# A change to a kernel

A Trainium2 kernel in raw Bass. Each change is traced through the code before it is run; then its result is given, and at the end why.

## The kernel

This version passes the check below. Parts that the changes do not touch are left out, as marked.

~~~python
from contextlib import ExitStack, contextmanager
import concourse.bass as bass
from concourse import mybir
P = 128
BATCH, SEQ, D = 16, 64, 256
TOK = BATCH * SEQ
NT = TOK // P
KC = D // P
BANK = 512
EPS_LN = 1e-5
ALU = mybir.AluOpType
ACT = mybir.ActivationFunctionType
# ... lines 13 to 23 left out
    def take(self, *dims, rows=P, dt=F32):
        n = 1
        for d in dims:
            n *= d
        words = (n + 1) // 2 if dt == BF16 else n
        assert self.at + words <= self.cols, (self.at, words, self.cols)
        ap = self.tensor[0:rows, self.at:self.at + words]
        self.at += words
        if dt not in (F32, F32R):
            ap = ap.bitcast(dt)
        if len(dims) > 1:
            names = "abcde"[:len(dims)]
            ap = ap.rearrange("p (" + " ".join(names) + ") -> p " + " ".join(names),
                              **{c: d for c, d in zip(names[1:], dims[1:])})
        return ap
# ... lines 39 to 55 left out
        self.eng, self.sem, self.n = eng, sem, 0
# ... lines 57 to 65 left out
def bc(ap, dim, n):
    lst = [list(p) for p in ap.ap]
    lst.insert(dim, [0, n])
    return bass.AP(tensor=ap.tensor, offset=ap.offset, ap=lst)
# ... lines 70 to 92 left out
def layernorm(k, eps=EPS_LN):
    nc, x, h, hT, ps = k.nc, k.x, k.h, k.hT, k.ps
    stats, mv, std, rstd = k.nstats, k.nmv, k.nstd, k.nrstd
# ... lines 96 to 146 left out
def norm_scale(k, s, act, i, grouped=False):
    nc = k.nc
    act.wait_ge(s["n_shift"], i + 1)
    for j in (2 * i, 2 * i + 1):
        to, of = k.h[:, j, :], k.x[:, j, :]
        if grouped:
            to = to.rearrange("p (g n d) -> p n g d", g=GQA_G, d=GQA_D)
            of = of.rearrange("p (n g d) -> p n g d", g=GQA_G, d=GQA_D)
        nc.scalar.activation(to, of, ACT.Identity, bias=k.nshift[:, j:j + 1],
                             scale=k.nrstd[:, j:j + 1]).then_inc(s["n_normed"], 1)
# ... lines 157 to 182 left out
    d, eng = k.dram, k.nc.sync
# ... lines 184 to 194 left out
GQA_KV, GQA_G, GQA_D = 8, 4, 8
def load_gqa(k, w, sem):
    d, eng = k.dram, k.nc.sync
# ... lines 198 to 200 left out
    for half in range(2):
# ... lines 202 to 206 left out
    for half in range(2):
# ... lines 208 to 210 left out
def stage_gqa(k, w):
    nc, ps, x = k.nc, k.ps, k.x
# ... lines 213 to 222 left out
    scale = float(GQA_D) ** -0.5
# ... lines 224 to 226 left out
    def lift(eng, copy, s, j, half):
        eng.wait_ge(s["topped"], j + 1)
        copy(qa[lows[half], j % 3, :, :, :].rearrange("p b g q -> p b (g q)"), bc(ps[lows[half], 6, 0:D], 1, 2)).then_inc(s["lifted"], 1)
# ... lines 230 to 235 left out
    with k.stage("masked", "minus", "keyed", "vzero", "vones", "vals", "asked", "queried", "scored", "maxed", "topped", "lifted",
# ... lines 237 to 324 left out
        def _(pool):
# ... lines 326 to 329 left out
            pool.wait_ge(w.sem, w.loaded)
# ... lines 331 to 343 left out
        def _(act):
# ... lines 345 to 350 left out
            def exps(j, b):
# ... lines 352 to 354 left out
                nc.scalar.activation(pT[:, b, :, :].rearrange("p m q -> p (m q)"),
                                     ps[:, 2 + 2 * b:4 + 2 * b, :].rearrange("p a q -> p (a q)"), ACT.Exp,
                                     scale=scale).then_inc(s["expd"], 1)
            query(0)
            for t in range(NT + 1):
# ... lines 360 to 367 left out
                if t == 0:
                    act.wait_ge(w.sem, w.loaded)
                    act.wait_ge(s["vzero"], 1)
                    for g in range(2):
                        r = slice(64 * g, 64 * g + 64)
                        nc.scalar.copy(vb[r, :, :, g, 0:8], w.vt[r, :, :].rearrange("p b (m n d) -> p b m n d", n=2, d=8)[:, :, :, g, :]).then_inc(s["vals"], 1)
# ... lines 374 to 384 left out
        def _(dve):
# ... lines 386 to 403 left out
            dve.wait_ge(w.sem, w.loaded)
            nc.vector.tensor_tensor(mask, bc(w.gmask[:, 0:4], 1, 2), bc(w.gmask[:, 4:8], 1, 2), ALU.add).then_inc(s["masked"], 1)
            dve.wait_ge(s["masked"], 1)
            for rows in (slice(32, 64), slice(96, 128)):
                nc.vector.tensor_copy(mask[rows, :, :].rearrange("p b n -> p (b n)"), k.ident[rows, rows.start:rows.start + 8]).then_inc(s["masked"], 1)
# ... lines 409 to 424 left out
NH, DH = 16, 64
# ... lines 426 to 439 left out
def attend(k, block, s, t, key_rows, q_of, q_hooks, scale, causal=None, turn_banks=(2, 3), turned=True, lag=2):
    nc, ps, x = k.nc, k.ps, k.x
    @block.tensor
    def _(pe):
        def scores(h):
# ... lines 445 to 451 left out
            for b in range(BATCH):
                tok, at = b * SEQ, (b // 2) * SEQ
                last = nc.tensor.matmul(ps[64 * (b % 2):64 * (b % 2) + 64, 4 + hh, at:at + SEQ],
                                        q_of(h)[:, tok:tok + SEQ], t.kk[r0:r1, tok:tok + SEQ],
                                        start=causal is None, stop=True, skip_group_check=causal is not None,
                                        tile_position=(r0, 64 * (b % 2)))
# ... lines 458 to 506 left out
    def _(act):
        def copy_context(u, hh):
            act.wait_ge(s["pv"], u + 1)
            for jj in range(2):
                dst = t.ctxT[64 * hh:64 * hh + 64, u, :].rearrange("p (a j b q) -> p a j b q", j=2, b=2, q=SEQ)[:, :, jj]
                src = ps[64 * jj:64 * jj + 64, 6:8, :].rearrange("p c (a b e q) -> p (c a) b e q", a=2, b=2, e=2)[:, :, :, hh]
                nc.scalar.copy(dst, src).then_inc(s["ctx"], 1)
        for h in range(NH + lag + 5):
# ... lines 515 to 521 left out
            if lag + 2 <= h < NH + lag + 2:
# ... lines 523 to 526 left out
                nc.scalar.copy(t.pT[:, (g // 2) % 2, g % 2, :, :].rearrange("p a b -> p (a b)"), ps[:, turn_banks[g % 2], :]).then_inc(s["copied"], 1)
            if lag <= h < NH + lag:
                g = h - lag
                act.wait_ge(s["centred"], g + 1)
                nc.scalar.activation(t.pr[:, g % 3, :, :], t.pr[:, g % 3, :, :], ACT.Exp, scale=scale).then_inc(s["expd"], 1)
# ... lines 532 to 577 left out
def load_latent_cross(k, w, sem, L):
    d, eng = k.dram, k.nc.sync
# ... lines 580 to 594 left out
    else:
        w.kcq = r.take(NH, 192)
        of = d["const_rope192"]
        for e in range(2):
            eng.dma_start(w.table[64 * e:64 * e + 64, :, 0:2, :], of[0:64]).then_inc(sem, 16)
            for half in range(2):
                rows = slice(64 * half + 32 * e, 64 * half + 32 * e + 32)
                eng.dma_start(w.table[rows, 0, 2, :], of[64:96, 0, half]).then_inc(sem, 16)
                eng.dma_start(w.table[rows, 1, 2, :], of[64:96, 1, 1 - half]).then_inc(sem, 16)
# ... lines 604 to 606 left out
        rows = slice(64 * hh, 64 * hh + 64)
# ... lines 608 to 616 left out
def fold_cross(k, w, t, c1, qf):
    nc, ps = k.nc, k.ps
# ... lines 619 to 621 left out
    with k.stage("czero", "vzero", "vals", "c1", "c1s", "pm", "pms", "qf", "qfs", "rope", "dup", "kkT", "kks") as (block, s):
        @block.tensor
        def _(pe):
            pe.wait_ge(w.sem, w.loaded)
            def first_products(g):
                if g >= 2:
                    pe.wait_ge(s["c1s"], g - 1)
                for p in range(2):
                    for tile, apart, at_row, width, first in ((0, 64, 0, 64, 0), (1, 64, 0, 64, 96), (2, 32, 0, 32, 64), (2, 32, 64, 32, 160)):
                        at = (3 * p + tile) * DH
                        for e in range(2):
                            r, to = slice(64 * e, 64 * e + 64), at_row + apart * e
# ... lines 634 to 636 left out
            def output_products(g):
                if g:
                    pe.wait_ge(s["pms"], g)
                for i in range(4):
                    h = 4 * g + i
                    last = nc.tensor.matmul(ps[64 * (h % 2):64 * (h % 2) + 64, 2, (i // 2) * D:(i // 2 + 1) * D],
                                            w.kckv[:, h, :], w.wo[:, h, :], start=True, stop=True,
                                            tile_position=(0, 64 * (h % 2)))
# ... lines 645 to 670 left out
        def _(act):
            for g in range(4):
# ... lines 673 to 675 left out
                for e in range(2):
                    own = slice(64 * e, 64 * e + 64)
                    made = ps[:, 5 * (g % 2) + e, 0:384].rearrange("p (n a d) -> p n a d", n=2, a=3)
                    nc.scalar.copy(c1[own, 2 * g:2 * g + 2, 0:2, own], made[own, :, 0:2, :])
                    for lower in (32 * e, 64 + 32 * e):
                        ins = nc.scalar.copy(c1[lower:lower + 32, 2 * g:2 * g + 2, 2, own], made[lower:lower + 32, :, 2, :])
                ins.then_inc(s["c1s"], 1)
                act.wait_ge(s["pm"], g + 1)
                nc.scalar.copy(t.pm[:, 2 * g:2 * g + 2, :].rearrange("p a d -> p (a d)"), ps[:, 2, :]).then_inc(s["pms"], 1)
        @block.vector
        def _(dve):
            dve.wait_ge(w.sem, w.loaded)
# ... lines 688 to 701 left out
            for h in range(NH):
                dve.wait_ge(s["qf"], h + 1)
                e = h % 2
                made = ps[:, 3 + e, 0:384].rearrange("p (c q) -> p c q", c=2)
                nc.vector.tensor_copy(qf[:, :, h // 2, 0:2, 64 * e:64 * e + 64], made.rearrange("p c (a q) -> p c a q", a=2)[:, :, :, 0:64])
                nc.vector.tensor_copy(qf[:, :, h // 2, 2, :].rearrange("p c (a e q) -> p c a e q", a=2, e=2)[:, :, :, e],
                                      made.rearrange("p c (a q) -> p c a q", a=2)[:, :, :, 64:96]).then_inc(s["qfs"], 1)
# ... lines 709 to 713 left out
def stage_L1_both(k, w):
    nc, ps = k.nc, k.ps
# ... lines 716 to 728 left out
    with k.stage("proj", "tanh", "cut", "scan", "out", "hb", "xh", "xs", "vzero", "vals", "c1", "c1s", "c2", "c2s", "nf", "nfs",
                 "pm", "pms", "rope", "kkT", "kks", *NORM_SEMS) as (block, s):
        @block.tensor
        def _(pe):
# ... lines 733 to 774 left out
            def output_products(g):
                if g:
                    pe.wait_ge(s["pms"], g)
                for i in range(4):
                    h = 4 * g + i
                    last = nc.tensor.matmul(ps[64 * (h % 2):64 * (h % 2) + 64, 2, (i // 2) * D:(i // 2 + 1) * D],
                                            w.kckv[:, h, :], w.wo[:, h, :], start=True, stop=True,
                                            tile_position=(0, 64 * (h % 2)))
                last.then_inc(s["pm"], 1)
            pe.wait_ge(w.sem, w.loaded)
# ... lines 785 to 820 left out
        def _(act):
            def copy_first(g):
# ... lines 823 to 826 left out
                for e in range(2):
                    ins = nc.scalar.copy(cv[:, e], ps[0:96, e, 0:256].rearrange("p (a i d) -> p a i d", a=2, i=2))
                ins.then_inc(s["c1s"], 1)
            def copy_output(g):
                act.wait_ge(s["pm"], g + 1)
                nc.scalar.copy(pm[:, 2 * g:2 * g + 2, :].rearrange("p a d -> p (a d)"), ps[:, 2, :]).then_inc(s["pms"], 1)
            def copy_queries(g):
                act.wait_ge(s["nf"], g + 1)
                nc.scalar.copy(nf[:, :, 4 * g:4 * g + 4, :], ps[:, 4:6, :].rearrange("p c (i d) -> p c i d", d=P)[:, :, :, 0:DH]).then_inc(s["nfs"], 1)
            act.wait_ge(w.sem, w.loaded)
            for g, dst in enumerate((a, b)):
# ... lines 838 to 865 left out
        def _(pool):
            nc.gpsimd.memset(kvt, 0.0).then_inc(s["vzero"], 1)
            pool.wait_ge(w.sem, w.loaded)
# ... lines 869 to 872 left out
        def _(dve):
            def copy_second(g):
# ... lines 875 to 877 left out
                nc.vector.tensor_copy(c2[:, g % 2, :, :], ps[:, 3, :].rearrange("p (i d) -> p i d", d=P)[:, :, 0:DH]).then_inc(s["c2s"], 1)
            dve.wait_ge(w.sem, w.loaded)
            cos, sin = bc(w.rope[:, 0, :], 1, 8), w.rope[:, 1, :]
            for e in range(2):
                o, i = slice(32 * e, 32 * e + 32), slice(32 - 32 * e, 64 - 32 * e)
# ... lines 883 to 889 left out
            for jj in range(2):
                rows = slice(64 * jj, 64 * jj + 64)
# ... lines 892 to 918 left out
    qb = w.region.take(2, TOK)
    with k.stage(*CORE_SEMS) as (block, s):
        def pe_q(pe, h):
# ... lines 922 to 924 left out
            for c in range(KC):
                last = nc.tensor.matmul(ps[:, half, :], nf[:, c, 2 * u:2 * u + 2, :].rearrange("p h d -> p (h d)"),
                                        k.hT[:, c, half * BANK:(half + 1) * BANK], start=c == 0, stop=c == KC - 1)
            last.then_inc(s["q_proj"], 1)
        def act_q(act, h):
# ... lines 930 to 933 left out
            nc.scalar.copy(qb[:, u % 2, half * BANK:(half + 1) * BANK], ps[:, half, :]).then_inc(s["q_ready"], 1)
        attend(k, block, s, t, lambda h: (64 * (h % 2), 64 * (h % 2) + 64),
               lambda h: qb[64 * (h % 2):64 * (h % 2) + 64, (h // 2) % 2, :],
               {"pe": pe_q, "act": act_q, "ready": lambda h: 2 * (h // 2) + 2}, 1.0)
def none(*_):
    pass
def stage_L2_xattn(k, w):
    nc, ps = k.nc, k.ps
# ... lines 942 to 944 left out
    kvt = k.work.take(8, 2, DH)
    c1 = k.work.take(NH // 2, 3, P)
    w.region.at = 2 * 3 * SEQ
    kk = w.region.take(TOK)
# ... lines 949 to 952 left out
    qb = w.region.take(2, TOK)
# ... lines 954 to 960 left out
    with k.stage("cosed", "sined", "roped", *CORE_SEMS) as (block, s):
# ... lines 962 to 981 left out
        def dve_q(dve, v):
# ... lines 983 to 992 left out
            for half in range(2):
                there, here = slice(64 - 64 * half, 128 - 64 * half), slice(64 * half, 64 * half + 64)
                nc.vector.tensor_tensor(by_seq(sn[there, 2, :]), by_seq(seen[here, 2, :]),
                                        bc(w.table[here, 1, 2, :], 1, 4), ALU.mult).then_inc(s["sined"], 1)
        def copy_q(act, v):
# ... lines 998 to 1001 left out
            nc.scalar.copy(qb[:, u % 2, part * D:(part + 1) * D], ps[:, 2, 0:D]).then_inc(s["q_ready"], 1)
        def act_q(act, h):
# ... lines 1004 to 1011 left out
        attend(k, block, s, t, lambda h: (64 * (h % 2), 64 * (h % 2) + 64),
               lambda h: qb[64 * (h % 2):64 * (h % 2) + 64, (h // 2) % 2, :],
               {"pe": lambda pe, h: pe_q(pe, 2 * h), "pe_b": lambda pe, h: pe_q(pe, 2 * h + 1),
                "act": act_q, "act_b": lambda act, h: copy_q(act, 2 * h),
                "dve": lambda dve, h: dve_q(dve, 2 * h), "dve_b": lambda dve, h: dve_q(dve, 2 * h + 1), "ready": lambda h: 4 * (h // 2) + 4,
                "pe_last": lambda pe: narrow(pe, 2 * NH - 1), "act_last": lambda act: copy_q(act, 2 * NH - 1)},
# ... lines 1018 to 1024 stand in the diff
    w.qnT = r.take(NH, 192)
# ... lines 1026 to 1039 stand in the diff
    eng.dma_start(w.vT, d[p + "WvT"]).then_inc(sem, 16)
    eng.dma_start(w.wo, d[p + "Wo"].rearrange("(h p) d -> p h d", p=P)).then_inc(sem, 16)
    eng.dma_start(w.rope, d["const_rope64b"]).then_inc(sem, 16)
    of = d["const_rope64T"]
    eng.dma_start(w.ropeT[:, 0, :], of[:, 0, :]).then_inc(sem, 16)
# ... lines 1045 to 1066 stand in the diff
    with k.stage("sorted", "lat", "sq", "mean", "std", "rstd", "qn", "km", "kvn", "kra", "krb") as (block, s):
        @block.tensor
        def _(pe):
            pe.wait_ge(w.sem, w.loaded)
            for j in range(NT):
                for c in range(KC):
                    last = nc.tensor.matmul(ps[:, j, 0:384], k.hT[:, c, j * P:(j + 1) * P], w.all[:, c, :],
                                            start=c == 0, stop=c == KC - 1)
                last.then_inc(s["lat"], 1)
# ... lines 1076 to 1086 stand in the diff
                act.wait_ge(s["lat"], j + 1)
                if j:
                    act.wait_ge(s["sq"], 2 * j)
                nc.scalar.activation(sq, ps[:, j, 0:192], ACT.Square, accum_out=ss[:, 0, j:j + 1]).then_inc(s["sq"], 1)
                act.wait_ge(s["sq"], 2 * j + 1)
# ... lines 1092 to 1097 stand in the diff
            dve.wait_ge(s["sq"], 2 * NT)
            dve.wait_ge(w.sem, w.loaded)
            krv = kr[:, 0:8, :]
            nc.vector.tensor_tensor(km[:, :, 64:128], ps[:, :, 256:320], bc(w.rope[:, 0, :], 1, NT), ALU.mult).then_inc(s["kra"], 1)
            nc.vector.tensor_tensor(krv, ps[:, :, 320:384], bc(w.rope[:, 1, :], 1, NT), ALU.mult).then_inc(s["kra"], 1)
            dve.wait_ge(s["kra"], 2)
            nc.vector.tensor_tensor(km[:, :, 64:128], km[:, :, 64:128], krv, ALU.add).then_inc(s["krb"], 1)
            for g, n in ((0, 192), (1, 64)):
                nc.vector.tensor_scalar(ss[:, g, :], ss[:, g, :], 1.0 / n, EPS, ALU.mult, ALU.add).then_inc(s["mean"], 1)
            dve.wait_ge(s["std"], 1)
# ... lines 1108 to 1114 stand in the diff
    with k.stage("vzero", "t_qn", "t_km", "c_qn", "c_km", "c_lat", "t_kv", "kvs") as (block, s):
        @block.tensor
        def _(pe):
            for g in range(2):
# ... lines 1119 to 1125 stand in the diff
                last.then_inc(s["t_km"], 1)
            hold(k, 6, 10)
            pe.wait_ge(s["c_qn"], 2)
            pe.wait_ge(s["c_lat"], 2)
            for n in range(8):
                last = nc.tensor.transpose(ps[:, 0, n * DH:(n + 1) * DH], lat[:, n * P:(n + 1) * P], k.ident[0:64, 0:64])
            last.then_inc(s["t_kv"], 1)
        @block.gpsimd
        def _(pool):
            nc.gpsimd.memset(kvt, 0.0).then_inc(s["vzero"], 1)
        @block.vector
        def _(dve):
# ... lines 1138 to 1144 stand in the diff
                nc.vector.tensor_copy(kk[:, g * BANK:(g + 1) * BANK], ps[:, 4 + g, :]).then_inc(s["c_km"], 1)
                for jp in range(2):
                    ins = nc.vector.tensor_copy(
                        lat[:, (2 * g + jp) * 256:(2 * g + jp + 1) * 256].rearrange("p (b j t) -> p b j t", b=2, j=2),
                        ps[0:64, 4 + g, jp * 256:(jp + 1) * 256].rearrange("p (j b t) -> p b j t", j=2, b=2))
                ins.then_inc(s["c_lat"], 1)
            dve.wait_ge(s["t_kv"], 1)
            dve.wait_ge(s["vzero"], 1)
            for jj in range(2):
                rows = slice(64 * jj, 64 * jj + 64)
                nc.vector.tensor_copy(kvt[rows, :, jj, :], ps[rows, 0, :].rearrange("p (n d) -> p n d", d=DH)).then_inc(s["kvs"], 1)
    w.region.at = w.mark
    t = Latent(w.region, w.region, kk, kvt, w.pm, Region(k.h.rearrange("p j d -> p (j d)"), NT * D))
    cs = w.region.take(2, BANK)
    by_seq = lambda ap: ap.rearrange("p (b t) -> p b t", t=SEQ)
# ... lines 1160 to 1178 stand in the diff
            if u >= 2:
                act.wait_ge(s["scored"], 2 * u - 2)
            for e in range(2):
                nc.scalar.copy(qb[0:64, 2 * (u % 2) + e, tok], ps[64 * e:64 * e + 64, 1, :]).then_inc(s["q_top"], 1)
        def dve_q(dve, v):
            dve.wait_ge(s["r_proj"], v + 1)
# ... lines 1185 to 1187 left out
            for to, of in ((slice(0, 64), slice(64, 128)), (slice(64, 128), slice(0, 64))):
                nc.vector.tensor_tensor(by_seq(sn[to, v % 2, :]), by_seq(ps[of, 0, :]), bc(w.ropeT[of, 1, :], 1, 8),
                                        ALU.mult).then_inc(s["sined"], 1)
        @block.gpsimd
        def _(pool):
            for v in range(NH):
                u, tok = place(v)
                pool.wait_ge(s["cosed"], v + 1)
                pool.wait_ge(s["sined"], 2 * v + 2)
                pool.wait_ge(s["q_top"], 2 * v + 2)
                for e in range(2):
                    for half in range(2):
                        made = slice(64 * half + 32 * e, 64 * half + 32 * e + 32)
                        last = nc.gpsimd.tensor_tensor(qb[64 + 32 * half:96 + 32 * half, 2 * (u % 2) + e, tok], cs[made, v % 2, :],
# ... lines 1202 to 1208 stand in the diff
        self.mx, self.eq, self.mr = room.take(NT), room.take(NT, E), room.take(NT)
def pick_first(k, chain, vals, f, sel, picked=None):
    nc = k.nc
    E = vals.shape[-1]
# ... lines 1213 to 1241 left out
    d, eng, r = k.dram, k.nc.sync, w.region
# ... lines 1243 to 1253 left out
def stage_L0_ffn(k, w):
    nc, ps, x, E = k.nc, k.ps, k.x, 8
# ... lines 1256 to 1260 left out
    act1 = r.take(2, KC, TOK)
    combT = r.take(TOK, rows=E)
    h_top, h_rest = k.rounded.take(KC, TOK, dt=F32R), k.rounded.take(KC, TOK, dt=F32R)
    w_top, w_rest = k.rounded.take(2, KC, P, dt=F32R), k.rounded.take(2, KC, P, dt=F32R)
    half_weights = lambda q: w.fc1[:, q // 2, :, (q % 2) * P:(q % 2 + 1) * P]
    with k.stage("h_top", "h_rest", "w_top", "w_rest", "logits", "shifted", "exps", "chain", "comb", "combT", "cT", "h1", "gelu", "y", "acc", "bias", "biased",
# ... lines 1267 to 1270 left out
        def _(pe):
            pe.wait_ge(w.sem, w.loaded)
            route_logits(k, pe, w.gate, E, s["logits"])
            for e in range(E + 1):
                if e < E:
                    for m in range(2):
# ... lines 1277 to 1280 left out
                        for half in range(2):
# ... lines 1282 to 1284 left out
                            for c in range(KC):
                                for part, (a, b) in enumerate(((w_top, h_top), (w_top, h_rest), (w_rest, h_top))):
                                    last = nc.tensor.matmul(ps[:, 2 * m + half, :], a[:, q % 2, c, :],
                                                            b[:, c, half * BANK:(half + 1) * BANK],
                                                            start=c == 0 and part == 0, stop=c == KC - 1 and part == 2)
                            last.then_inc(s["h1"], 1)
                if e == 1:
                    pe.wait_ge(s["comb"], 1)
                    for j in range(NT):
                        last = nc.tensor.transpose(ps[0:E, 5 + j // 4, (j % 4) * P:(j % 4 + 1) * P], comb[:, j, :], k.ident)
# ... lines 1295 to 1322 left out
        def round_weights(act, q):
            nc.scalar.copy(w_top[:, q % 2], half_weights(q)).then_inc(s["w_top"], 1)
        @block.scalar
        def _(act):
            for c in range(KC):
                nc.scalar.copy(h_top[:, c, :], k.hT[:, c, :]).then_inc(s["h_top"], 1)
            act.wait_ge(w.sem, w.loaded)
# ... lines 1330 to 1333 left out
            for e in range(E):
                if e >= 2:
                    act.wait_ge(s["y"], 4 * (e - 1))
                for m in range(2):
                    for half in range(2):
                        act.wait_ge(s["h1"], 4 * e + 2 * m + half + 1)
                        nc.scalar.activation(act1[:, e % 2, m, half * BANK:(half + 1) * BANK], ps[:, 2 * m + half, :], ACT.Gelu,
# ... lines 1341 to 1345 left out
        def _(dve):
# ... lines 1347 to 1350 left out
            dve.wait_ge(w.sem, w.loaded)
# ... lines 1352 to 1382 left out
def load_L1_ffn(k, w, sem):
    d, eng, r = k.dram, k.nc.sync, w.region
    w.g, w.u, w.d = r.take(8, KC, D), r.take(8, KC, D), r.take(8, KC, D)
    w.low = [(r.take(2, D, rows=64), r.take(2, D, rows=64)) for _ in range(3)]
# ... lines 1387 to 1390 left out
    for (a, b), n in zip(w.low, "GUD"):
# ... lines 1392 to 1397 left out
def stage_L1_ffn(k, w):
    import math
    nc, ps, x, E = k.nc, k.ps, k.x, 8
# ... lines 1401 to 1412 left out
    with k.stage("h_top", "h_rest", "w_top", "w_rest", "low", "lowed", "logits", "z", "sig", "dist", "expd", "chain", "gu", "silu", "mid", "y", "acc",
# ... lines 1414 to 1417 left out
        def _(pe):
            pe.wait_ge(w.sem, w.loaded)
            route_logits(k, pe, w.router, E, s["logits"])
            def low_rank(part):
# ... lines 1422 to 1424 left out
                last.then_inc(s["low"], 1)
# ... lines 1426 to 1462 left out
        def _(pool):
            for q in range(2 * E):
                pool.wait_ge(s["w_top"], 2 * q + 2)
                for i, t in enumerate(half_weights(q)):
                    nc.gpsimd.tensor_tensor(w_rest[:, q % 2, i], t, w_top[:, q % 2, i], ALU.subtract).then_inc(s["w_rest"], 1)
        def round_weights(act, q):
            if q == 12:
                act.wait_ge(s["lowed"], 6)
            for i, t in enumerate(half_weights(q)):
                nc.scalar.copy(w_top[:, q % 2, i], t).then_inc(s["w_top"], 1)
        @block.scalar
        def _(act):
            for c in range(KC):
                nc.scalar.copy(h_top[:, c, :], k.hT[:, c, :]).then_inc(s["h_top"], 1)
            act.wait_ge(w.sem, w.loaded)
# ... lines 1478 to 1481 left out
            nc.scalar.activation(wt, dist, ACT.Exp, scale=-1.0 / 0.1).then_inc(s["expd"], 1)
            nc.scalar.activation(fb, dist, ACT.Exp, scale=-1.0 / 0.3).then_inc(s["expd"], 1)
# ... lines 1484 to 1492 left out
        def _(dve):
# ... lines 1494 to 1497 left out
            dve.wait_ge(w.sem, w.loaded)
# ... lines 1499 to 1501 left out
            def add_low(part):
                dve.wait_ge(s["low"], part + 1)
# ... lines 1504 to 1534 left out
            def products(e):
                for i in range(4):
# ... lines 1537 to 1540 left out
                    nc.vector.tensor_tensor(mid[:, e % 2, i // 2, (i % 2) * BANK:(i % 2 + 1) * BANK], sil[:, n % 2, :],
# ... lines 1542 to 1563 left out
def load_L2_ffn(k, w, sem):
    d, eng, r = k.dram, k.nc.sync, w.region
    w.mask = r.take(32, KC, D)
    w.wT, w.router, w.scale = k.fixed.take(KC, D), k.fixed.take(KC, 32), k.fixed.take(D)
# ... lines 1568 to 1570 left out
    eng.dma_start(w.scale, row_on_all(d[p + "scale"])).then_inc(sem, 16)
# ... lines 1572 to 1574 left out
BLOCKS = (TOK - 32) // P + 32
def stage_L2_ffn(k, w):
    nc, ps, x, h, E = k.nc, k.ps, k.x, k.h, 32
    MAGIC = 1.5 * 2 ** 23
    GROUP, LOADS, STORES, TURNED, WEIGHTS = 3, 4, 3, 3, 4
# ... lines 1580 to 1586 left out
    before, every = r.take(P, dt=BF16), r.take(P, dt=BF16)
# ... lines 1588 to 1599 left out
    with k.stage("logits", "shifted", "exps", "chain", "ternary", "masked", "order", "sel", "ranks", "spots", "table",
                 "sent", "slots0", "slots1", "slots2", "slots3", "sorted", "sortedT", "y", "ys", "kept0", "kept1", "kept2",
                 *(f"back{j}" for j in range(NT)), "added", "nope", "noped", "pm", "pms", *NORM_SEMS) as (block, s):
        loaded = lambda g: (s[f"slots{g % LOADS}"], 16 * (g // LOADS + 1))
        kept = lambda g: (s[f"kept{g % STORES}"], 16 * (g // STORES + 1))
        @block.tensor
        def _(pe):
            def turn(b):
                g, n = divmod(b, GROUP)
                if n == 0:
                    pe.wait_ge(*loaded(g))
                if b >= 4:
                    pe.wait_ge(s["sortedT"], b - 3)
                for c in range(KC):
                    last = nc.tensor.transpose(ps[:, b % 4, c * P:(c + 1) * P], slots[:, g % LOADS, n, c * P:(c + 1) * P], k.ident)
                last.then_inc(s["sorted"], 1)
# ... lines 1616 to 1620 left out
                for c in range(KC):
                    last = nc.tensor.matmul(ps[:, 4 + b % 4, 0:D], sortedT[:, b % TURNED, c, :], weight[:, b % WEIGHTS, c, :],
                                            start=c == 0, stop=c == KC - 1)
                last.then_inc(s["y"], 1)
            def fold_nope(g):
# ... lines 1626 to 1635 stand in the diff
                    pe.wait_ge(s["pms"], g - 1)
                for i in range(4):
                    at = 4 * g + i
                    last = nc.tensor.matmul(ps[64 * (at % 2):64 * (at % 2) + 64, g % 2, (i // 2) * D:(i // 2 + 1) * D],
                                            k.next.vT[:, at, :], k.next.wo[:, at, :], start=True, stop=True,
                                            tile_position=(0, 64 * (at % 2)))
                last.then_inc(s["pm"], 1)
            pe.wait_ge(w.sem, w.loaded)
# ... lines 1644 to 1653 left out
            pe.wait_ge(k.next.sem, k.next.loaded)
# ... lines 1655 to 1657 left out
            pe.wait_ge(s["noped"], 4)
# ... lines 1659 to 1668 left out
        def _(act):
            act.wait_ge(s["shifted"], 1)
            nc.scalar.activation(pr, pr, ACT.Exp).then_inc(s["exps"], 1)
            def copy_turned(b):
                act.wait_ge(s["sorted"], b + 1)
                if b >= TURNED:
                    act.wait_ge(s["y"], b - TURNED + 1)
# ... lines 1676 to 1683 stand in the diff
            copy_turned(1)
            for b in range(BLOCKS):
                if b + 2 < BLOCKS:
                    copy_turned(b + 2)
                g, n = divmod(b, GROUP)
# ... lines 1689 to 1691 left out
                nc.scalar.copy(ys[:, g % STORES, n, :], ps[:, 4 + b % 4, 0:D]).then_inc(s["ys"], 1)
            norm_scalar_part(k, s, act, (0, 1))
        @block.sync
        def _(sp):
            def load(g):
                sem, _ = loaded(g)
                if g >= LOADS:
                    sp.wait_ge(s["sorted"], GROUP * (g - LOADS + 1))
# ... lines 1700 to 1728 left out
        def _(dve):
# ... lines 1730 to 1736 left out
            dve.wait_ge(w.sem, w.loaded)
# ... lines 1738 to 1740 left out
            nc.vector.tensor_tensor(w.wT, w.wT, bc(w.scale, 1, KC), ALU.mult).then_inc(s["ternary"], 1)
# ... lines 1742 to 1756 left out
            row = slice(0, 1)
# ... lines 1758 to 1778 left out
def load_L3_ffn(k, w, sem):
    d, eng, r = k.dram, k.nc.sync, w.region
    w.a, w.b, w.router = r.take(KC, BANK), r.take(4, D), r.take(KC, 8)
# ... lines 1782 to 1786 left out
def stage_L3_ffn(k, w):
    nc, ps, x, E, R = k.nc, k.ps, k.x, 8, 64
# ... lines 1789 to 1794 left out
    low, lowT = r.take(2, BANK), r.take(2, BANK)
    with k.stage("logits", "shifted", "exps", "chain", "low", "kept", "turned", "copied", "y", "added") as (block, s):
        @block.tensor
        def _(pe):
            pe.wait_ge(w.sem, w.loaded)
            route_logits(k, pe, w.router, E, s["logits"])
            for i in range(NT + 2):
                if i < NT:
# ... lines 1803 to 1806 left out
                    last.then_inc(s["low"], 1)
                if 1 <= i <= NT:
# ... lines 1809 to 1812 left out
                    for q in range(4):
                        last = nc.tensor.transpose(ps[:, 2 + j % 2, q * P:(q + 1) * P], low[:, j % 2, q * P:(q + 1) * P], k.ident)
# ... lines 1815 to 1824 left out
        def _(act):
            act.wait_ge(s["shifted"], 1)
            nc.scalar.activation(pr, pr, ACT.Exp).then_inc(s["exps"], 1)
            for j in range(NT):
# ... lines 1829 to 1831 left out
                nc.scalar.copy(lowT[:, j % 2, :], ps[:, 2 + j % 2, :]).then_inc(s["copied"], 1)
        @block.vector
        def _(dve):
# ... lines 1835 to 1840 left out
            for j in range(NT + 2):
                if j < NT:
                    dve.wait_ge(s["low"], j + 1)
                    if j >= 2:
                        dve.wait_ge(s["turned"], j - 1)
                    nc.vector.tensor_tensor(low[:, j % 2, :].rearrange("p (e r) -> p e r", r=R),
# ... lines 1847 to 1851 left out
    d, eng, r = k.dram, k.nc.sync, w.region
# ... lines 1853 to 1862 left out
def stage_L2_attn(k, w):
    nc, ps, x = k.nc, k.ps, k.x
    k.work.clear()
    r = w.region
    qT, kexp = r.take(KC, TOK), r.take(KC, 2, TOK)
# ... lines 1868 to 1872 left out
    with k.stage("bk", "qk", "copied", "xb") as (block, s):
        @block.tensor
        def _(pe):
            pe.wait_ge(w.sem, w.loaded)
# ... lines 1877 to 1884 left out
        def _(pool):
            pool.wait_ge(w.sem, w.loaded)
            nc.gpsimd.tensor_tensor(x, x, bc(w.bo, 1, NT), ALU.add).then_inc(s["xb"], 1)
        @block.vector
        def _(dve):
            dve.wait_ge(w.sem, w.loaded)
# ... lines 1891 to 1897 left out
        def _(act):
            act.wait_ge(w.sem, w.loaded)
            act.wait_ge(s["bk"], 2)
            for m in range(2):
                act.wait_ge(s["qk"], m + 3)
                for g in range(2):
                    nc.scalar.activation(kexp[:, m, g, :], ps[:, 4 + 2 * m:6 + 2 * m, :].rearrange("p a b -> p (a b)"), ACT.Identity,
                                         bias=bk[:, g, m:m + 1], scale=w.pmask[:, g:g + 1]).then_inc(s["copied"], 1)
    blank = k.work.take(D)
    with k.stage("v", "vzero", "vals", "scored", "maxed", "centred", "expd", "summed", "recip", "probs", "turned", "copied", "pv",
# ... lines 1908 to 1914 left out
        def _(pe):
# ... lines 1916 to 1947 left out
            def weigh(u):
# ... lines 1949 to 1952 left out
                for b in range(BATCH):
                    last = nc.tensor.matmul(ps[32 * i:32 * i + 32, 4 + b // 8, (b % 8) * SEQ:(b % 8 + 1) * SEQ],
                                            vblk[:, b, u, :, :].rearrange("p g d -> p (g d)"),
                                            pT[:, u % 2, b // 2, 64 * (b % 2):64 * (b % 2) + 64], start=True, stop=True,
                                            tile_position=(0, 32 * i))
# ... lines 1958 to 1980 left out
        def copy_turned(act, u):
# ... lines 1982 to 1984 left out
            for n in range(2):
                nc.scalar.copy(pT[:, u % 2, 4 * n:4 * n + 4, :].rearrange("p a b -> p (a b)"), ps[:, 2 + n, :]).then_inc(s["copied"], 1)
# ... lines 1987 to 1991 left out
        def _(act):
            for u in range(8):
                act.wait_ge(s["centred"], u + 1)
                nc.scalar.activation(pr[:, u % 2, :, :], pr[:, u % 2, :, :], ACT.Exp, scale=0.25).then_inc(s["expd"], 1)
# ... lines 1996 to 2004 left out
        def _(dve):
            dve.wait_ge(s["vzero"], 1)
            for n in range(4):
                dve.wait_ge(s["v"], n + 1)
                for g in range(2):
                    rows = slice(64 * g, 64 * g + 64)
                    ins = nc.vector.tensor_copy(vblk[rows, 4 * n:4 * n + 4, :, g, :],
                                                ps[rows, n, :].rearrange("p (b h d) -> p b h d", b=4, d=16))
                ins.then_inc(s["vals"], 1)
# ... lines 2014 to 2046 left out
    d, eng, r = k.dram, k.nc.sync, w.region
# ... lines 2048 to 2052 left out
    w.rows = r.take(2, NH0)
# ... lines 2054 to 2067 left out
    for half in range(2):
# ... lines 2069 to 2073 left out
def stage_L0_attn(k, w):
    nc, ps, x = k.nc, k.ps, k.x
# ... lines 2076 to 2088 left out
    with k.stage("proj", "conv", "silu", "gate", "gated", "ba", "bac") as (block, s):
        @block.tensor
        def _(pe):
            pe.wait_ge(w.sem, w.loaded)
# ... lines 2093 to 2128 left out
        def _(act):
# ... lines 2130 to 2138 left out
            nc.scalar.copy(decay, ba[:, :, 6:12]).then_inc(s["bac"], 1)
# ... lines 2140 to 2142 left out
    with k.stage("z", "az", "e", "ln", "ea", "g", "sq", "ss", "lns", "rinv", "unit", "vT", "vc", "wn") as (block, s):
        @block.tensor
        def _(pe):
            for n in range(4):
# ... lines 2147 to 2152 left out
                last.then_inc(s["ss"], 1)
# ... lines 2154 to 2164 left out
        def _(act):
            act.wait_ge(s["az"], 1)
            nc.scalar.activation(e, az, ACT.Exp, scale=-1.0).then_inc(s["e"], 1)
# ... lines 2168 to 2171 left out
            for n in (0, 2):
                for m in (n, n + 1):
                    act.wait_ge(s["ss"], m + 1)
# ... lines 2175 to 2178 left out
                for m in (n, n + 1):
                    act.wait_ge(s["lns"], m + 1)
                    nc.scalar.activation(rinv[:, m % 2, :], rinv[:, m % 2, :], ACT.Exp, scale=-0.5).then_inc(s["rinv"], 1)
        @block.vector
        def _(dve):
# ... lines 2184 to 2195 left out
            for n in range(4):
                if n + 2 < 4:
                    dve.wait_ge(s["ss"], n + 1)
# ... lines 2199 to 2208 left out
    k.work.at, r.at = mark
# ... lines 2210 to 2228 left out
    with k.stage(*names) as (block, s):
# ... lines 2230 to 2238 left out
        def _(pe):
# ... lines 2240 to 2247 left out
            def products(h, q, bank):
                n, rows = h // 3, slice(32 * (h % 3), 32 * (h % 3) + 32)
                for j in range(NT):
                    for half, own in enumerate(halves):
                        last = nc.tensor.matmul(ps[own, bank, j * SEQ:(j + 1) * SEQ], qk[rows, 2 + n, tokens(j, half)],
                                                qk[rows, q + n, tokens(j, half)], start=True, stop=True,
                                                tile_position=(32 * (h % 3), SEQ * half))
# ... lines 2255 to 2269 left out
            def first(h, l):
# ... lines 2271 to 2297 left out
            def solve(h):
                pe.wait_ge(s["R"], nth(h, 5, 5))
                for j in range(NT):
                    for half, own in enumerate(halves):
                        last = nc.tensor.matmul(ps[own, 3 * (h % 2), j * DV0:(j + 1) * DV0], Rm[h % 4][own, j, :],
                                                vt[own, j, h * DV0:(h + 1) * DV0], start=True, stop=True,
                                                tile_position=(SEQ * half, SEQ * half))
# ... lines 2305 to 2383 left out
        def _(act):
# ... lines 2385 to 2389 left out
            def copy_w(h, l):
# ... lines 2391 to 2393 left out
                nc.scalar.copy(flat(Wm[h % 2]), ps[:, 3 * (h % 2), :]).then_inc(s["Ws"], 1)
            for h in range(2):
                exps(h)
            for pair in range(3):
# ... lines 2398 to 2403 left out
                for h in (a, b):
# ... lines 2405 to 2407 left out
                    nc.scalar.copy(flat(Um[h % 2]), ps[:, 3 * (h % 2), :]).then_inc(s["Us"], 1)
# ... lines 2409 to 2413 left out
        def _(dve):
# ... lines 2415 to 2440 left out
            for own in halves:
                nc.vector.tensor_copy(eye[own, :], k.ident[own, own]).then_inc(s["eye"], 1)
# ... lines 2443 to 2474 left out
    k.work.at = mark[0] + NT * 384
    sq, oT = r.take(NT, 384), k.work.take(NT, 3, P)
    ss, std = k.work.take(NT, NH0), k.work.take(NT, NH0)
    heads = lambda t: t.rearrange("p j (h d) -> p j h d", d=DV0)
    with k.stage("sq", "ss", "eps", "std", "rstd", "on", "og", "turned", "copied", "y", "added",
                 *NORM_SEMS) as (block, s):
        @block.scalar
        def _(act):
            nc.scalar.activation(sq, o_tm, ACT.Square).then_inc(s["sq"], 1)
            act.wait_ge(s["eps"], 1)
            nc.scalar.activation(std, ss, ACT.Sqrt).then_inc(s["std"], 1)
            for j in range(NT):
                act.wait_ge(s["turned"], j + 1)
                nc.scalar.copy(oT[:, j, :, :].rearrange("p a b -> p (a b)"), ps[:, j % 4, 0:384]).then_inc(s["copied"], 1)
# ... lines 2489 to 2505 left out
        def _(dve):
            dve.wait_ge(s["sq"], 1)
            nc.vector.tensor_reduce(ss.rearrange("p j h -> p (j h)"), sq.rearrange("p j (h d) -> p (j h) d", d=DV0), AX.X, ALU.add).then_inc(s["ss"], 1)
            dve.wait_ge(s["ss"], 1)
            nc.vector.tensor_scalar(ss, ss, 1.0 / DV0, 1e-5, ALU.mult, ALU.add).then_inc(s["eps"], 1)
            dve.wait_ge(s["std"], 1)
            nc.vector.reciprocal(ss, std).then_inc(s["rstd"], 1)
# ... lines 2513 to 2553 left out
def decoder(nc, dram, out):
    with ExitStack() as ctx:
# ... lines 2556 to 2558 left out
        arena = ctx.enter_context(nc.sbuf_tensor("fixed", [P, fixed_cols], F32))
        wreg = [ctx.enter_context(nc.sbuf_tensor(f"weights{i}", [P, W_COLS[i]], F32)) for i in range(2)]
        work_cols = total - fixed_cols - sum(W_COLS)
        k.ps = ctx.enter_context(nc.psum_tensor("ps", [P, 8, BANK], F32))
        fixed = Region(arena, fixed_cols)
        k.fixed = fixed
# ... lines 2565 to 2567 left out
        k.ident = fixed.take(P)
# ... lines 2569 to 2694 left out
~~~

## The check

Each version is built for the chip and then run in the instruction-level simulator with its race detector on. The run must end, and the outputs must be finite and agree with the reference within bounds. A version can fail by a data race, a semaphore race, a deadlock, NaN or inf, wrong values, a read of memory that it has not written, or a refusal by the build. The simulator fills memory that was never written with NaN and refuses most reads of bytes that still belong to an earlier tile.

## Change 1, to the kernel above

~~~diff
--- before.py
+++ after.py
@@ -1018,7 +1018,7 @@
                1.0, turn_banks=(3, 3), lag=3)
 def load_L3_attn(k, w, sem):
     d, eng, r = k.dram, k.nc.sync, w.region
-    w.nope = r.take(2, NH // 2, P, rows=96)
+    w.nope, w.low = r.take(NH // 2, P), r.take(NH // 2, P)
     w.pm = r.take(NH // 2, D)
     w.all = r.take(KC, 384)
     w.mark = r.at
@@ -1026,14 +1026,14 @@
     w.kT = r.take(NH, DH)
     w.vT = r.take(NH, DH)
     w.wo = r.take(NH, D)
-    w.rot = r.take(2, NH, DH, rows=96)
+    w.rot, w.rot_low = r.take(NH, DH), r.take(NH, DH, rows=64)
     w.rope = k.fixed.take(2, DH)
     w.ropeT = k.fixed.take(2, SEQ)
-    w.qw = k.fixed.take(2, rows=96)
+    w.qw = k.fixed.take(2)
     w.kw = k.fixed.take(DH)
     p = "L3_attn_"
-    for a in range(2):
-        eng.dma_start(w.rot[:, a, :, :], d[p + "Wq_rot"][96 * a:96 * a + 96]).then_inc(sem, 16)
+    eng.dma_start(w.rot, d[p + "Wq_rot"][0:P]).then_inc(sem, 16)
+    eng.dma_start(w.rot_low, d[p + "Wq_rot"][P:192]).then_inc(sem, 16)
     eng.dma_start(w.all, d[p + "Wall"].rearrange("(c p) s -> p c s", p=P)).then_inc(sem, 16)
     eng.dma_start(w.qnT, d[p + "Wq_nopeT"]).then_inc(sem, 16)
     eng.dma_start(w.kT, d[p + "WkT"]).then_inc(sem, 16)
@@ -1045,22 +1045,26 @@
     for n in range(4):
         rows = slice(32, 64) if n < 2 else slice(0, 32)
         eng.dma_start(w.ropeT[32 * n:32 * n + 32, 1, :], of[rows, 1, :]).then_inc(sem, 16)
-    eng.dma_start(w.qw, d[p + "q_norm_w"]).then_inc(sem, 16)
+    of = d[p + "q_norm_w"]
+    eng.dma_start(w.qw[0:96, 0:1], of[:, 0:1]).then_inc(sem, 16)
+    eng.dma_start(w.qw[96:P, 0:1], of[0:32, 1:2]).then_inc(sem, 16)
+    for e in range(2):
+        eng.dma_start(w.qw[64 * e:64 * e + 64, 1:2], of[32:96, 1:2]).then_inc(sem, 16)
     eng.dma_start(w.kw, row_on_all(d[p + "kv_norm_w"])).then_inc(sem, 16)
-    return 16 * 15
+    return 16 * 18
 def stage_L3_attn(k, w):
     nc, ps = k.nc, k.ps
     k.work.clear()
     EPS = 1e-6
     kk = k.work.take(TOK)
     kvt = k.work.take(8, 2, DH)
-    qnT = k.work.take(2, TOK, rows=96)
-    rot = k.work.take(2, NH // 2, P, rows=96)
+    qnT = k.work.take(2, TOK)
+    rot = k.work.take(NH // 2, P)
     ss = k.work.take(2, NT)
     rstd = k.work.take(2, NT)
     qb = k.work.take(4, TOK)
     sn = k.work.take(2, BANK)
-    qn = k.h.rearrange("p j d -> p (j d)")[:, 0:NT * 192].rearrange("p (j d) -> p j d", j=NT)
+    qn = k.h
     km = qb[:, 0, :].rearrange("p (j d) -> p j d", j=NT)
     sq = qb[:, 1, 0:192]
     kr = qb[:, 2, :].rearrange("p (a d) -> p a d", d=DH)
@@ -1076,11 +1080,12 @@
         @block.gpsimd
         def _(pool):
             pool.wait_ge(w.sem, w.loaded)
-            to = rot.rearrange("p a u (n e q) -> p a u n e q", n=2, e=2)
-            of = w.rot.rearrange("p a (u e) (n q) -> p a u e n q", e=2, n=2)
-            for e in range(2):
-                for n in range(2):
-                    nc.gpsimd.tensor_copy(to[:, :, :, n, e, :], of[:, :, :, e, n, :]).then_inc(s["sorted"], 1)
+            for made, loaded in ((rot, w.rot), (w.low[0:64], w.rot_low)):
+                to = made.rearrange("p u (n e q) -> p u n e q", n=2, e=2)
+                of = loaded.rearrange("p (u e) (n q) -> p u e n q", e=2, n=2)
+                for e in range(2):
+                    for n in range(2):
+                        nc.gpsimd.tensor_copy(to[:, :, n, e, :], of[:, :, e, n, :]).then_inc(s["sorted"], 1)
         @block.scalar
         def _(act):
             for j in range(NT):
@@ -1092,6 +1097,10 @@
                 nc.scalar.activation(sq[:, 0:64], ps[:, j, 192:256], ACT.Square, accum_out=ss[:, 1, j:j + 1]).then_inc(s["sq"], 1)
             act.wait_ge(s["mean"], 2)
             nc.scalar.activation(rstd, ss, ACT.Sqrt).then_inc(s["std"], 1)
+            act.wait_ge(s["rstd"], 1)
+            for j in range(NT):
+                nc.scalar.activation(qn[:, j, P:D].rearrange("p (e d) -> p e d", e=2), bc(ps[:, j, P:192], 1, 2), ACT.Copy,
+                                     scale=ss[:, 0, j:j + 1]).then_inc(s["qn"], 1)
         @block.vector
         def _(dve):
             dve.wait_ge(s["lat"], NT)
@@ -1108,7 +1117,7 @@
             nc.vector.reciprocal(ss, rstd).then_inc(s["rstd"], 1)
             dve.wait_ge(s["rstd"], 1)
             for j in range(NT):
-                nc.vector.tensor_scalar(qn[:, j, :], ps[:, j, 0:192], ss[:, 0, j:j + 1], None, ALU.mult).then_inc(s["qn"], 1)
+                nc.vector.tensor_scalar(qn[:, j, 0:P], ps[:, j, 0:P], ss[:, 0, j:j + 1], None, ALU.mult).then_inc(s["qn"], 1)
                 nc.vector.scalar_tensor_tensor(km[:, j, 0:64], ps[:, j, 192:256], ss[:, 1, j:j + 1], w.kw,
                                                ALU.mult, ALU.mult).then_inc(s["kvn"], 1)
     lat = qb[0:64, 1, :]
@@ -1119,7 +1128,7 @@
                 for i in range(4):
                     j = 4 * g + i
                     for a in range(2):
-                        last = nc.tensor.transpose(ps[0:96, 2 * g + a, i * P:(i + 1) * P], qn[:, j, 96 * a:96 * a + 96], k.ident)
+                        last = nc.tensor.transpose(ps[:, 2 * g + a, i * P:(i + 1) * P], qn[:, j, a * P:a * P + P], k.ident)
                 last.then_inc(s["t_qn"], 1)
                 for i in range(4):
                     last = nc.tensor.transpose(ps[:, 4 + g, i * P:(i + 1) * P], km[:, 4 * g + i, :], k.ident)
@@ -1138,7 +1147,7 @@
             for g in range(2):
                 dve.wait_ge(s["t_qn"], g + 1)
                 for a in range(2):
-                    ins = nc.vector.tensor_scalar(qnT[:, a, g * BANK:(g + 1) * BANK], ps[0:96, 2 * g + a, :], w.qw[:, a:a + 1], None,
+                    ins = nc.vector.tensor_scalar(qnT[:, a, g * BANK:(g + 1) * BANK], ps[:, 2 * g + a, :], w.qw[:, a:a + 1], None,
                                                   ALU.mult)
                 ins.then_inc(s["c_qn"], 1)
                 dve.wait_ge(s["t_km"], g + 1)
@@ -1160,19 +1169,18 @@
     with k.stage("r_proj", "n_proj", "q_top", "cosed", "sined", *CORE_SEMS) as (block, s):
         def place(v):
             return v // 2, slice((v % 2) * BANK, (v % 2 + 1) * BANK)
-        def projected(pe, v, kind, made):
+        def projected(pe, v):
             u, tok = place(v)
-            for a in range(2):
-                last = nc.tensor.matmul(ps[:, 1 - kind, :], (w.nope, rot)[kind][:, a, u, :], qnT[:, a, tok], start=a == 0, stop=a == 1)
-            last.then_inc(s[made], 1)
-        def rotated_rows(pe, v):
             if v:
                 pe.wait_ge(s["sined"], 2 * v)
-            projected(pe, v, 1, "r_proj")
-        def other_rows(pe, v):
+            nc.tensor.matmul(ps[:, 0, :], rot[:, u, :], qnT[:, 0, tok], start=True, stop=False)
             if v:
                 pe.wait_ge(s["q_top"], 2 * v)
-            projected(pe, v, 0, "n_proj")
+            nc.tensor.matmul(ps[:, 1, :], w.nope[:, u, :], qnT[:, 0, tok], start=True, stop=False)
+            for to, made in ((0, "r_proj"), (1, "n_proj")):
+                rows = slice(64 * to, 64 * to + 64)
+                nc.tensor.matmul(ps[:, to, :], w.low[rows, u, :], qnT[rows, 1, tok], start=False, stop=True,
+                                 tile_position=(64 * to, 0)).then_inc(s[made], 1)
         def act_q(act, v):
             u, tok = place(v)
             act.wait_ge(s["n_proj"], v + 1)
@@ -1202,7 +1210,7 @@
                                                        sn[made, v % 2, :], ALU.add)
                 last.then_inc(s["q_ready"], 1)
         attend(k, block, s, t, lambda h: (0, P), lambda h: qb[:, 2 * ((h // 2) % 2) + h % 2, :],
-               {"pe": rotated_rows, "pe_b": other_rows, "act": none, "act_b": act_q, "dve": dve_q,
+               {"pe": projected, "act": none, "act_b": act_q, "dve": dve_q,
                 "ready": lambda h: 2 * (h // 2) + 2}, 192 ** -0.5, causal=k.causal, turned=False, lag=3)
 class First:
     def __init__(self, room, E):
@@ -1626,10 +1634,10 @@
                 if g >= 2:
                     pe.wait_ge(s["noped"], g - 1)
                 for i in range(4):
-                    for a in range(2):
-                        last = nc.tensor.matmul(ps[0:96, 2 + g % 2, (a * 4 + i) * DH:(a * 4 + i + 1) * DH],
-                                                k.next.qnT[:, 4 * g + i, 96 * a:96 * a + 96], k.next.kT[:, 4 * g + i, :],
-                                                start=True, stop=True)
+                    for a, (first, to) in enumerate(((0, 0), (P, 64))):
+                        last = nc.tensor.matmul(ps[to:P, 2 + g % 2, (a * 4 + i) * DH:(a * 4 + i + 1) * DH],
+                                                k.next.qnT[:, 4 * g + i, first:first + P - to], k.next.kT[:, 4 * g + i, :],
+                                                start=True, stop=True, tile_position=(0, to))
                 last.then_inc(s["nope"], 1)
             def fold_out(g):
                 if g >= 2:
@@ -1676,8 +1684,9 @@
                 nc.scalar.copy(sortedT[:, b % TURNED].rearrange("p c t -> p (c t)"), ps[:, b % 4, 0:KC * P]).then_inc(s["sortedT"], 1)
             for g in range(4):
                 act.wait_ge(s["nope"], g + 1)
-                nc.scalar.copy(k.next.nope[:, :, 2 * g:2 * g + 2, :],
-                               ps[0:96, 2 + g % 2, :].rearrange("p (a i d) -> p a i d", a=2, i=2)).then_inc(s["noped"], 1)
+                for made, rows, half in ((k.next.nope, slice(0, P), 0), (k.next.low, slice(64, P), 1)):
+                    ins = nc.scalar.copy(made[rows, 2 * g:2 * g + 2, :].rearrange("p u d -> p (u d)"), ps[rows, 2 + g % 2, half * D:half * D + D])
+                ins.then_inc(s["noped"], 1)
                 act.wait_ge(s["pm"], g + 1)
                 nc.scalar.copy(k.next.pm[:, 2 * g:2 * g + 2, :].rearrange("p a d -> p (a d)"), ps[:, g % 2, :]).then_inc(s["pms"], 1)
             copy_turned(0)
~~~

### Trace

1. Inventory, in diff order.
- load_L3_attn: `w.nope` becomes two [128, 8, 128] tiles, `w.nope` and `w.low`. `w.rot` becomes [128, 16, 64] plus `w.rot_low` with 64 rows. `w.qw` gets 128 rows. There are three more DMAs, and the return value goes from 15 to 18 increments of 16.
- stage_L3_attn: `qnT` has 128 rows, `rot` is [8, 128], and `qn` is all of `k.h`.
- Pool sorts into `rot` and `w.low[0:64]`, incrementing `sorted`.
- Scalar gets a wait on `rstd` and eight Copy activations that read PSUM bank j columns 128:192. Vector's `qn` op narrows to columns 0:128.
- Transposes use 128 rows in banks 0 to 3, and the `w.qw` multiply follows.
- Projection: two hooks become one. Banks 0 and 1 are used, with row tiles for the low part.
- fold_nope and its copies in stage_L2_ffn: banks 2 and 3, semaphore `noped`.

2. Do the loads and sizes agree? The `nope` pair was 2*8*128 = 2048 columns and is now 1024 + 1024. The `rot` pair was 2*16*64 = 2048 and is now 1024 + 1024, so `w.mark` and later offsets stay. Work shrinks by 1024 columns through `rot`. Two rot DMAs stay two, and one `qw` DMA becomes four, so 15 + 3 = 18 matches `return 16 * 18`.

3. Is `w.qw` right? The old shape means `of[r, a]` is weight 96a + r. Column 0 rows 0:96 take weights 0 to 95, and rows 96:128 take `of[0:32, 1]`, weights 96 to 127. Column 1 takes `of[32:96, 1]`, weights 128 to 191, once in each half. Every row is written before the multiply by `w.qw[:, a:a + 1]`.

4. fold_nope, g = 0, i = 0. For a = 0, `first`=0 and `to`=0: stationary columns 0:128 go to `ps[0:128, 2, 0:64]`. For a = 1, `first`=128 and `to`=64: columns 128:192, 64 wide, go to `ps[64:128, 2, 256:320]` with tile position (0, 64). The widths agree. With i = 3 the last column range is 448:512. Each product has its own `start=True` and nothing accumulates, so clearing the bank's bits costs nothing.

5. The copies read `ps[:, bank, 0:256]` into `nope[:, 2g:2g+2]`, and `ps[64:128, bank, 256:512]` into `low[64:128, 2g:2g+2]`. Head 4g+i lands at u = 2g + i//2, columns 64*(i%2), as before. `noped` still rises by one per g, on the later of two Scalar instructions. The Trainium skill gives Scalar a strict FIFO queue, and PE's waits of g-1 and 4 still count correctly.

6. Pool sorting: `made` (n e q) is 2*2*32 = 128, and `loaded` splits 16 into 8*2 and 64 into 2*32. Both views are [rows, 8, 32] per copy. `w.low[0:64]` comes from Pool and rows 64:128 from the earlier stage, so all 128 rows are filled and disjoint. `sorted` reaches 8 instead of 4; no wait on it is printed.

7. Does the duplicated part of `qn` line up? The output `qn[:, j, 128:256]` viewed as [2, 64] receives columns 128:192 twice. Transpose a = 1 therefore gives `qnT[:, 1]` the same 64 dimensions in rows 0:64 and 64:128. The low matmul at `to`=0 pairs `w.low[0:64]` (rotated) with `qnT[0:64, 1]` in bank 0. At `to`=1 it pairs the nope rows 64:128 with bank 1. Contraction is 128 + 64 = 192. The values agree.

8. Projection order, v = 0: main bank 0, main bank 1, low bank 0 (rows 0:64), low bank 1 (rows 64:128). The two row tiles that may overlap go to different banks. For v = 1 the waits are `sined` 2 and `q_top` 2, which dve_q(0) and act_q(0) give after `r_proj` 1 and `n_proj` 1. For v = 15 they are 30 and 30.

9. Can the `q_top` wait, now in the earlier hook, close a cycle? act_q(v-1) needs `scored` of 2u-2 with u = (v-1)//2: for v = 9 that is 6. These are heads scored in earlier trips. The hook placement inside attend is left out, so no cycle is shown. A dictionary without `pe_b` is also passed by the L1 stage.

10. The Scalar addition. `act.wait_ge(s["rstd"], 1)` is met by Vector's `reciprocal(ss, rstd)`, so `ss` is final and both engines only read it. Sources and destinations are legal: Scalar may read PSUM, and `scale` is a [P, 1] operand. `qn` is incremented by both engines, with no printed wait in this stage.

11. What orders Scalar against Vector on PSUM here? Vector passes `dve.wait_ge(s["rstd"], 1)` on the same increment. At j = 0 it reads `ps[:, 0, 0:P]` and then `ps[:, 0, 192:256]`, while Scalar reads `ps[:, 0, P:192]`. All are bank 0 and all four quadrants. The columns are disjoint, yet the skill's PSUM page says Scalar and Vector on one bank and quadrant collide, reads against reads included.

12. Is there a later wait that separates them? For j = 1 to 7 neither loop waits on the other: Scalar increments `qn`, Vector increments `qn` and `kvn`, and neither is waited on. Each loop walks bank j in the same order from a common release, so overlap at j = 0 is nearly immediate. Before the change, Vector passed `dve.wait_ge(s["sq"], 2 * NT)` before its first PSUM read, and Scalar never read PSUM after its squares in this stage. The edit removes that separation.

13. Destinations: Scalar writes `qn` columns 128:256 and Vector 0:128 of each j, so SBUF holds no overlap. The next stage's transposes come after the block.

14. Weighing: layout, counts, values and accumulation close. The fault left is the unordered pair of Scalar and Vector reads on the same PSUM bank and quadrants, arising on the first trip. Whether the detector treats two reads of disjoint columns as a bank conflict is the open point. By the stated hardware rule it is one, so the forecast is a PSUM bank conflict in the L3 attention latent stage.

Verdict before the run: it fails with a data race (chance of passing: 42 in 100).

### Result

The version was refused by the build.

~~~text
ValueError: Your last dimension for in_L3_attn_q_norm_w ap.ap=[[2, 96]] isn't contiguous! This results in O(n) DMAs for 1 element each. Fix or silence with `dma_start(..., allow_slow_non_contiguous=True)` or `with nc.allow_non_contiguous_dma(reason=...)`, which add [1, 1] padding
  line 2701, in kernel: decoder(nc, dram, out)
  line 2596, in decoder: start_loads(n + 1)
  line 2592, in start_loads: w.loaded = SUBLAYERS[STAGES[n]][0](k, w, w.sem)
  line 1049, in load_L3_attn: eng.dma_start(w.qw[0:96, 0:1], of[:, 0:1]).then_inc(sem, 16)
~~~

## Trying a fix

The message refuses `eng.dma_start(w.qw[0:96, 0:1], of[:, 0:1])` while the loads are built. The access pattern `[[2, 96]]` is the DRAM source: 96 single elements, each two elements from the next. The old DMA copied both columns of each row, a run of two. The change cut the table by column, so `of[0:32, 1:2]` and the two `of[32:96, 1:2]` loads repeat the slip with 32 and 64 elements. Step 3 checked only which weight lands where. This repair is to read whole rows and still supply weights 0 to 127 and two copies of 128 to 191. Loading the [96, 2] table once and letting Pool arrange it on chip needs no more of `k.fixed`, whose limit is not printed; two `k.work` columns fit in the 1024 released. One DMA replaces four, so the count returns to 15.

~~~diff
--- before.py
+++ after.py
@@ -1030,5 +1030,5 @@
     w.rope = k.fixed.take(2, DH)
     w.ropeT = k.fixed.take(2, SEQ)
-    w.qw = k.fixed.take(2)
+    w.qw = k.fixed.take(2, rows=96)
     w.kw = k.fixed.take(DH)
     p = "L3_attn_"
@@ -1046,11 +1046,7 @@
         rows = slice(32, 64) if n < 2 else slice(0, 32)
         eng.dma_start(w.ropeT[32 * n:32 * n + 32, 1, :], of[rows, 1, :]).then_inc(sem, 16)
-    of = d[p + "q_norm_w"]
-    eng.dma_start(w.qw[0:96, 0:1], of[:, 0:1]).then_inc(sem, 16)
-    eng.dma_start(w.qw[96:P, 0:1], of[0:32, 1:2]).then_inc(sem, 16)
-    for e in range(2):
-        eng.dma_start(w.qw[64 * e:64 * e + 64, 1:2], of[32:96, 1:2]).then_inc(sem, 16)
+    eng.dma_start(w.qw, d[p + "q_norm_w"]).then_inc(sem, 16)
     eng.dma_start(w.kw, row_on_all(d[p + "kv_norm_w"])).then_inc(sem, 16)
-    return 16 * 18
+    return 16 * 15
 def stage_L3_attn(k, w):
     nc, ps = k.nc, k.ps
@@ -1065,4 +1061,5 @@
     qb = k.work.take(4, TOK)
     sn = k.work.take(2, BANK)
+    qw = k.work.take(2)
     qn = k.h
     km = qb[:, 0, :].rearrange("p (j d) -> p j d", j=NT)
@@ -1081,4 +1078,9 @@
         def _(pool):
             pool.wait_ge(w.sem, w.loaded)
+            nc.gpsimd.tensor_copy(qw[0:96, 0:1], w.qw[:, 0:1]).then_inc(s["sorted"], 1)
+            nc.gpsimd.tensor_copy(qw[96:P, 0:1], w.qw[0:32, 1:2]).then_inc(s["sorted"], 1)
+            for n in range(4):
+                at = 32 + 32 * (n % 2)
+                nc.gpsimd.tensor_copy(qw[32 * n:32 * n + 32, 1:2], w.qw[at:at + 32, 1:2]).then_inc(s["sorted"], 1)
             for made, loaded in ((rot, w.rot), (w.low[0:64], w.rot_low)):
                 to = made.rearrange("p u (n e q) -> p u n e q", n=2, e=2)
@@ -1148,5 +1150,5 @@
                 dve.wait_ge(s["t_qn"], g + 1)
                 for a in range(2):
-                    ins = nc.vector.tensor_scalar(qnT[:, a, g * BANK:(g + 1) * BANK], ps[:, 2 * g + a, :], w.qw[:, a:a + 1], None,
+                    ins = nc.vector.tensor_scalar(qnT[:, a, g * BANK:(g + 1) * BANK], ps[:, 2 * g + a, :], qw[:, a:a + 1], None,
                                                   ALU.mult)
                 ins.then_inc(s["c_qn"], 1)
~~~

The DMA again reads rows of two adjacent elements. Six Pool copies after the load wait fill every row of both `qw` columns, and the multiply reads them one stage later, across the same boundary that `rot` relies on. `sorted` reaches 14, with no wait on it printed. The new partition shifts move at most 32 rows. The larger risk was hidden by the build error: Scalar and Vector still read the same PSUM banks unordered, and a Copy takes a per-partition scale. Chance of passing: 66 in 100.

The patched version failed with a data race.

~~~text
RaceCondition: Serialization hazard (Pool instruction with Q7 core 2 reading SBUF partitions 32-47 then Pool instruction with Q7 core 0 reading SBUF partitions 32-47): the earlier instruction is Pool instruction #177 and engine Pool is only synchronized with Pool instructions through #176 when the current instruction issues; two Q7 cores both reading, or both writing, the same 16 SBUF partitions at the same time can corrupt data and hang the Pool engine (seen on trn2 hardware). Make the Pool engine wait for the earlier instruction's completion before it issues the current one.
Earlier instruction:
I-12266 :  PL TensorCopy wait:S[weights_of_8]>=240 out=[dt.float32@work_8_set+10272:[[12296, 96], [1, 1]]] in=[dt.float32@fixed_set+7801:[[7872, 96], [1, 1]]]  update:S[sorted_17]++1
Current instruction:
[cut]
~~~

### A second try, on top of the first

The build refusal is gone; the first patch itself made the fault now shown. Its first Pool copy reads 96 rows of `w.qw` from partition 0, so core 2 reads partitions 32-47. The current instruction is cut from the message, but core 0 on partitions 32-47 fits an operand starting at 32: the column 1 copies at `at` = 32. No wait stands between them, and the next two copies, from 0 and 32, overlap the same way. Here the partition shifts are to leave Pool. Vector has no such cores and already waits for `w.loaded`, so all six copies go there. The bank conflict of steps 11 and 12 is mended too: Scalar, released on `rstd`, reads the banks Vector still reads. `kvn` counts Vector's six copies and eight products, so Scalar waits for `NT + 6`.

~~~diff
--- before.py
+++ after.py
@@ -1078,9 +1078,4 @@
         def _(pool):
             pool.wait_ge(w.sem, w.loaded)
-            nc.gpsimd.tensor_copy(qw[0:96, 0:1], w.qw[:, 0:1]).then_inc(s["sorted"], 1)
-            nc.gpsimd.tensor_copy(qw[96:P, 0:1], w.qw[0:32, 1:2]).then_inc(s["sorted"], 1)
-            for n in range(4):
-                at = 32 + 32 * (n % 2)
-                nc.gpsimd.tensor_copy(qw[32 * n:32 * n + 32, 1:2], w.qw[at:at + 32, 1:2]).then_inc(s["sorted"], 1)
             for made, loaded in ((rot, w.rot), (w.low[0:64], w.rot_low)):
                 to = made.rearrange("p u (n e q) -> p u n e q", n=2, e=2)
@@ -1101,4 +1096,5 @@
             nc.scalar.activation(rstd, ss, ACT.Sqrt).then_inc(s["std"], 1)
             act.wait_ge(s["rstd"], 1)
+            act.wait_ge(s["kvn"], NT + 6)
             for j in range(NT):
                 nc.scalar.activation(qn[:, j, P:D].rearrange("p (e d) -> p e d", e=2), bc(ps[:, j, P:192], 1, 2), ACT.Copy,
@@ -1109,4 +1105,9 @@
             dve.wait_ge(s["sq"], 2 * NT)
             dve.wait_ge(w.sem, w.loaded)
+            nc.vector.tensor_copy(qw[0:96, 0:1], w.qw[:, 0:1]).then_inc(s["kvn"], 1)
+            nc.vector.tensor_copy(qw[96:P, 0:1], w.qw[0:32, 1:2]).then_inc(s["kvn"], 1)
+            for n in range(4):
+                at = 32 + 32 * (n % 2)
+                nc.vector.tensor_copy(qw[32 * n:32 * n + 32, 1:2], w.qw[at:at + 32, 1:2]).then_inc(s["kvn"], 1)
             krv = kr[:, 0:8, :]
             nc.vector.tensor_tensor(km[:, :, 64:128], ps[:, :, 256:320], bc(w.rope[:, 0, :], 1, NT), ALU.mult).then_inc(s["kra"], 1)
~~~

Pool is left with its sorting copies, all starting at partition 0, so each core keeps to its own rows. Each Vector copy has one SBUF input and writes cells that no other copy touches. Vector's path to its last `kvn` never waits on the new Scalar loop, so `NT + 6` = 14 is reached without a cycle. The remaining risks are Copy with a per-partition scale, and hazards of the merged projection order inside the left-out parts of attend. Chance of passing: 77 in 100.

The patched version passed the check.

The run confirms that the build accepts the whole-row load and that Vector's copies clear the Pool hazard; the patched version was not run on a chip. The fault is cured. The `kvn` wait was not tested alone, and it orders more than is needed: by the printed code, `j + 7` inside the loop would already keep Scalar off bank j until Vector's last read of it. In the second try, "the next two copies, from 0 and 32" is false: after the first copy at 32 they start at 64, 32 and 64, and each of these reads overlaps the first copy's 96 rows under another core.

## Why change 1 failed

The deciding rule is the builder's, from the message: in a raw Bass kernel like this one, a DMA whose last dimension is not contiguous, here 96 single elements two apart, is refused unless the kernel allows it explicitly. The Trainium skill's page on DMA says that a strided last dimension lowers to one descriptor per element, which is a cost. Before the change, the load of the whole `q_norm_w` kept both columns of each row together.

The second fault, brought in by the first try, has a rule of its own: in a Pool compute instruction the Q7 cores are counted from the operand's start partition, so overlapping operands that start at different partitions can put different cores on the same 16 partitions. Two such Pool instructions that both read, or both write, those partitions need a wait or an explicit drain between them, operands that keep each partition on one core, or another engine. The sorting copies all start at partition 0 and keep each core on its own rows.

On a chip. The build refuses this version, so no program exists and nothing reaches a chip.

The trace in hindsight. Step 3 is where the fault was missed. Its placement of the weights holds, but it checked only which weights reach which rows and stopped at "Every row is written before the multiply", taking for granted that the four loads could be built. Its own reading, weight 96a + r at `of[r, a]`, shows two columns, and a slice of one column leaves no contiguous run. Step 2 counted these same DMAs for the semaphore only and never looked at their patterns. Step 14 is false where it calls the PSUM pair "The fault left", since the refused loads were a fault too, and its verdict of a data race was wrong about this version.

Steps 11 and 12 named another fault: Scalar and Vector reading PSUM bank j with nothing between them. No run showed it: the build stopped first, then the Pool hazard was reported, and the last patch added a wait against it. The skill's PSUM page supports it, reads against reads included. In the patched version `act.wait_ge(s["kvn"], NT + 6)` holds Scalar until Vector's last PSUM read of this stage is done. The recounts of 18 loads, `sorted` 8 and `scored` 6 hold for the version traced.

To carry over. When a change slices a tensor that a DMA used to move whole, write out the [step, count] pairs that remain and check that the last dimension is contiguous, or that the kernel allows the strided form on purpose, besides checking which values land where. If on-chip copies take over the placement, check the start partitions of their operands against the rules of the engine that runs them.
